# Gated attention with per-channel decay, then a top-two mixture of experts

A Trainium2 kernel in raw Bass, and a series of changes to it. Each change is traced through the code, then its result is given.

The kernel works on T token rows in G groups of GT = 512: an attention stage fills `x_all` and `u_all`, and `experts` then applies a router and E = 8 expert networks. In `experts` the tensor engine transposes `u_all`, forms the router logits, computes K = 32 hidden blocks per group with `hidden` into four rotating banks of `ps`, and sums them with `back` into banks `Y` and `Y + 1`. The scalar engine evacuates PSUM and applies Silu twice per block in `block_out`, giving `h` and `h_hi`, and the vector engine forms `h_lo` in `low`, picks the two largest gates and accumulates experts in `gather`. The engines are ordered only by semaphores: `h_full`, `h_act`, `h_split` and `y_step` count blocks, and `centred`, `exp_done`, `gates_ready`, `gates_turned` and `gates_t_ready` order the gate computation. Some of these semaphores start with a credit, such as 2 on `h_split` and HR = 4 on `y_step`, which lets the first blocks run ahead.

## The inputs

The reference program's inputs, by name, type and shape:

~~~text
L0_attn_x: float32 [8, 256, 128]
L0_attn_WQ: float32 [1024, 128]
L0_attn_bQ: float32 [1024]
L0_attn_WK: float32 [1024, 128]
L0_attn_bK: float32 [1024]
L0_attn_WV: float32 [1024, 128]
L0_attn_bV: float32 [1024]
L0_attn_WO: float32 [128, 1024]
L0_attn_bO: float32 [128]
L0_attn_Wg: float32 [1024, 128]
L0_attn_bg: float32 [1024]
L0_attn_alpha_logit: float32 [16, 64]
L0_attn_ln_gamma: float32 [128]
L0_attn_ln_beta: float32 [128]
L0_ffn_W1: float32 [8, 512, 128]
L0_ffn_W2: float32 [8, 128, 512]
L0_ffn_Wr: float32 [8, 128]
~~~

## The kernel

This version passes the check below. Parts that the changes do not touch are left out, as marked.

~~~python
from contextlib import ExitStack
import concourse.bass as bass
from concourse import mybir
ALU = mybir.AluOpType
ACT = mybir.ActivationFunctionType
F32 = mybir.dt.float32
F32R = mybir.dt.float32r
I8 = mybir.dt.int8
I32 = mybir.dt.int32
AX = mybir.AxisListType
P = 128
SEQ = 256
D = 128
HEADS, DH = 16, 64
PAIRS = HEADS // 2
CH = HEADS * DH
E, DFF = 8, 512
FB = DFF // P
EPS = 1e-5
GT = 512
LOGIT_MIN = -3.5
LEVELS = [16, 8, 4, 2, 1]
MID, S32, S64, S128 = 0, SEQ, SEQ + SEQ // 2, 2 * SEQ
VER = 5 * SEQ // 2
NEG = -3.0e38
def build(nc, x, w_in, w_out, b_in, b_v, cols, alpha, alpha_row, w1, w2, w_router, out):
    T = x.shape[0]
    NT = T // P
    G = T // GT
    TG = GT // P
    NB = GT // SEQ
    outer = ExitStack()
    with outer:
        def sb(name, shape, dt=F32, ctx=outer):
            return ctx.enter_context(nc.sbuf_tensor(name, shape, dt))
        def sem(name, ctx=outer):
            return ctx.enter_context(nc.semaphore(name))
# ... lines 38 to 52 left out
def attention(nc, sb_, sem_, x, w_in, w_out, b_in, b_v, cols, alpha, alpha_row, w1, w2, w_router,
# ... lines 54 to 56 left out
    with ctx:
        def sb(name, shape, dt=F32):
            return sb_(name, shape, dt, ctx)
        def sem(name):
            return sem_(name, ctx)
# ... lines 62 to 65 left out
        STG, CHUNK = 2, 512
# ... lines 67 to 77 left out
        mask = sb("mask", [P, 1 + len(LEVELS), 3, P], I8)
        xn = sb("xn", [P, GT])
        xn_hi = sb("xn_hi", [P, GT], F32R)
        xn_lo = sb("xn_lo", [P, GT], F32R)
        v_sb = sb("v_sb", [P, TG, CH])
        q_raw = sb("q_raw", [P, GT])
        k_raw = sb("k_raw", [P, GT])
        gate = sb("gate", [P, 2, GT])
        qv = sb("qv", [P, 2, NB, VER])
        kv = sb("kv", [P, 2, NB, VER])
        a_sb = sb("a_sb", [P, NB, 2, 3 * P])
        og = sb("og", [P, GT])
        z = sb("z", [P, TG, D])
        stats = sb("stats", [P, TG, 6])
# ... lines 92 to 99 left out
        eps_col = sb("eps_col", [P, 1])
        og_hi = sb("og_hi", [P, GT], F32R)
        og_lo = sb("og_lo", [P, GT], F32R)
        y_sb = sb("y_sb", [P, GT])
        al_row = v_sb[0:1, TG - 1, :]
        causal = og[:, 0:3 * P].rearrange("p (t q) -> p t q", t=3)
        it = y_sb[:, 0:2 * P].bitcast(I32).rearrange("p (a q) -> p a q", a=2)
        ring = ctx.enter_context(nc.psum_tensor("ring", [P, 2, 512], F32))
        sc = ctx.enter_context(nc.psum_tensor("sc", [P, NB, 2, 512], F32))
        ps_o = ctx.enter_context(nc.psum_tensor("ps_o", [P, 512], F32))
        ps_y = ctx.enter_context(nc.psum_tensor("ps_y", [P, 512], F32))
# ... lines 111 to 161 left out
        FIRST = len(chunks)
# ... lines 163 to 183 left out
        LAST_USES = len(body_uses) + 1
# ... lines 185 to 187 left out
        def use_of(kind, own=True):
            if not own:
                return ahead + start_uses.index(kind)
            return LAST_USES - 1 if kind == ("last_y",) else body_uses.index(kind)
        def full_at(i, g):
            return i // 2 + 1 if g is None else len(start_uses) // 2 + g * (len(body_uses) // 2) + i // 2 + 1
# ... lines 194 to 204 left out
        def _(sp):
            xv = x.rearrange("(t p) d -> p t d", p=P)
            def rows_in(g):
                sp.dma_start(x_all[:, g * TG:(g + 1) * TG, :], xv[:, g * TG:(g + 1) * TG, :])\
                  .then_inc(x0_in if g == 0 else x_loaded, 16)
            rows_in(0)
            small = [(col[:], cols), (bi[:], b_in), (bv[:], b_v.to_broadcast([P, CH])), (al_row, alpha_row),
                     (wr_sb[:], w_router)]
            for n, (src, _, _, c) in enumerate(chunks):
                if n == FIRST:
                    for g in range(1, G):
                        rows_in(g)
                if n in staged and staged.index(n) >= STG:
                    sp.wait_ge(lo_done, staged[staged.index(n) - STG] + 1)
                sp.dma_start(landing[n], src[:, c:c + CHUNK]).then_inc(arrival[n][0], 16)
                if n < len(small):
                    sp.dma_start(*small[n]).then_inc(small_in, 16)
        @block.gpsimd
        def _(pool):
            nc.gpsimd.memset(ident[:], 1.0).then_inc(mask_ready, 1)
            nc.gpsimd.memset(causal, 1.0).then_inc(mask_ready, 1)
            pool.wait_ge(mask_ready, 2)
            nc.gpsimd.affine_select(out=ident[:], in_=ident[:], compare_op=ALU.is_equal, fill=0.0, base=0,
                                    pattern=[[1, P]], channel_multiplier=-1).then_inc(ident_ready, 1)
            for t in (0, 2):
                nc.gpsimd.affine_select(out=causal[:, t, :], in_=causal[:, t, :], compare_op=ALU.is_ge, fill=0.0,
                                        base=0, pattern=[[1, P]], channel_multiplier=-1).then_inc(mask_ready, 1)
            nc.gpsimd.iota(it[:, 0, :], pattern=[[1, P]], base=0, channel_multiplier=0).then_inc(iota_ready, 1)
            nc.gpsimd.iota(it[:, 1, :], pattern=[[0, P]], base=0, channel_multiplier=1).then_inc(iota_ready, 1)
            nc.gpsimd.memset(a_sb[:], 0.0).then_inc(zeros_ready, 1)
            for n, (_, hi, lo, c) in enumerate(chunks):
                h, l = hi[:, c:c + CHUNK], lo[:, c:c + CHUNK]
                if n < FIRST:
                    pool.wait_ge(hi_done, n + 1)
                else:
                    pool.wait_ge(*arrival[n])
                    nc.gpsimd.tensor_copy(h, landing[n]).then_inc(ffn_split, 1)
                    pool.wait_ge(ffn_split, n - FIRST + 1)
                nc.gpsimd.tensor_tensor(l, landing[n], h.bitcast(F32), ALU.subtract).then_inc(lo_done, 1)
        @block.scalar
        def _(act):
            act.dma_start(al[:], alpha).then_inc(al_in, 16)
            def high(n):
                _, hi, _, c = chunks[n]
                act.wait_ge(*arrival[n])
                nc.scalar.activation(hi[:, c:c + CHUNK], landing[n], ACT.Copy).then_inc(hi_done, 1)
            def deviations(g, which):
                act.wait_ge(stats_done, 2 * g + which + 1)
                nc.scalar.activation(std[:], mv[:, :, 1], ACT.Sqrt, bias=eps_col[:, 0:1])\
                  .then_inc(std_done, 1)
            def rows_of(buf, g, t):
                return buf[:, bass.ds(g * TG + t, 1), :].rearrange("p a d -> p (a d)")
            def normalised(dst, src, g, rstd_, shift_):
                act.sem_inc(scale_turn, 1)
                for t in range(TG):
                    last = nc.scalar.activation(dst(t), rows_of(src, g, t), ACT.Identity, bias=shift_[:, t:t + 1],
                                                scale=rstd_[:, t:t + 1])
                return last
            def write_u(g):
                act.wait_ge(scale_ready, 2 * g + 1)
                normalised(lambda t: rows_of(u_all, g, t), x_all, g, rstd, shift).then_inc(u_ready, 1)
            def write_z(g):
                act.wait_ge(scale_ready, 2 * g + 2)
                normalised(lambda t: z[:, t, :], u_all, g, rstd, shift).then_inc(z_ready, 1)
            def filled(i, g):
                act.wait_ge(ring_full[i % 2], full_at(i, g))
                return ring[:, i % 2, :]
            def xn_out(g, i, at):
                src = filled(i, at)
                nc.scalar.activation(xn_hi[:], src, ACT.Identity, bias=col[:, 2:3], scale=col[:, 1:2])
                nc.scalar.activation(xn[:], src, ACT.Identity, bias=col[:, 2:3], scale=col[:, 1:2])\
                  .then_inc(xn_raw, 1)
            def evac_qk(p, g, uses, at):
                for j, dst in enumerate((q_raw, k_raw)):
                    src = filled(uses[j], at)
                    act.wait_ge(ver_ready, 2 * (PAIRS * g + p) + j + 1)
                    nc.scalar.activation(dst[:], src, ACT.Identity, bias=bi[:, j, p:p + 1]).then_inc(raw_ready, 1)
            def evac_gate(p, g, uses, at):
                src = filled(uses[2], at)
                act.wait_ge(og_ready, PAIRS * g + p + 1)
                nc.scalar.activation(gate[:, p % 2, :], src, ACT.Silu, bias=bi[:, 2, p:p + 1])\
                  .then_inc(gate_ready, 1)
            def uses_of(p, own=True):
                return [use_of(("proj", p, j), own) for j in range(3)]
            act.wait_ge(eps_ready, 1)
            nc.scalar.activation(std3[:, 0:1], eps_col[:, 0:1], ACT.Sqrt)
            deviations(0, 0)
# ... lines 292 to 294 left out
            write_z(0)
            act.wait_ge(al_in, 16)
            nc.scalar.activation(pow_up[:, :, 1], al[:], ACT.Sigmoid).then_inc(sig_done, 1)
            for n in range(1, 4):
                high(n)
            act.wait_ge(small_in, 5 * 16)
            xn_out(0, 0, None)
            for n in range(4, FIRST):
# ... lines 303 to 310 left out
            def body(g, last):
                for p in range(3, PAIRS):
                    evac_qk(p, g, uses_of(p), g)
                    evac_gate(p, g, uses_of(p), g)
                    if not last and p in (3, 5):
                        deviations(g + 1, (p - 3) // 2)
                    if not last and p == 4:
                        write_u(g + 1)
                    if not last and p == 6:
                        write_z(g + 1)
                if not last:
                    xn_out(g + 1, use_of(("turn_z", 0), False), g)
                    ahead_uses = uses_of(0, False)
                    evac_qk(0, g + 1, ahead_uses, g)
                act.wait_ge(wo_done, 1 + PAIRS * g + PAIRS)
                nc.scalar.activation(y_sb[:], ps_y[:], ACT.Identity, bias=col[:, 0:1]).then_inc(y_ready, 1)
                if not last:
                    evac_gate(0, g + 1, ahead_uses, g)
                    evac_qk(1, g + 1, uses_of(1), g + 1)
                    evac_gate(1, g + 1, uses_of(1), g + 1)
                    evac_qk(2, g + 1, uses_of(2), g + 1)
                act.wait_ge(stats3_done, g + 1)
                nc.scalar.activation(std3[:], mv3[:, :, 1], ACT.Sqrt, bias=eps_col[:, 0:1]).then_inc(std3_done, 1)
                if not last:
                    evac_gate(2, g + 1, uses_of(2), g + 1)
                act.wait_ge(scale3_ready, g + 1)
                normalised(lambda t: rows_of(u_all, g, t), x_all, g, rstd3, shift3).then_inc(u3_ready, 1)
            with act.Fori(0, G - 1) as g:
                body(g, False)
            body(G - 1, True)
        @block.tensor
        def _(pe):
            def three(dst, w_hi, w_lo, x_hi, x_lo, start=True, stop=True):
                nc.tensor.matmul(dst, w_hi, x_hi, start=start, stop=False)
                nc.tensor.matmul(dst, w_hi, x_lo, start=False, stop=False)
                return nc.tensor.matmul(dst, w_lo, x_hi, start=False, stop=stop)
            def at(i, before=None):
                if before:
                    pe.wait_ge(*before)
                return ring[:, i % 2, :], ring_full[i % 2]
            def turn(dst, full, src):
                for t in range(TG):
                    mm = nc.tensor.transpose(dst[:, t * P:(t + 1) * P], src[:, t * P:(t + 1) * P], ident[:])
                mm.then_inc(full, 1)
            def value(use, bank):
                dst, full = bank
                h, t = divmod(use, TG)
                rows, c = slice(t * P, (t + 1) * P), slice(h * 512, (h + 1) * 512)
                three(dst, xn_hi[:, rows], xn_lo[:, rows], wi_hi[:, 3, c], wi_lo[:, 3, c]).then_inc(full, 1)
            def proj(p, j, bank):
                dst, full = bank
                c = slice(p * P, (p + 1) * P)
                three(dst, wi_hi[:, j, c], wi_lo[:, j, c], xn_hi[:], xn_lo[:]).then_inc(full, 1)
            z_flat = z[:].rearrange("p t d -> p (t d)")
            def body(g, last, levels):
                R = 1 + len(levels)
# ... lines 367 to 375 left out
                def diagonal(p, b, r, c0):
                    h = slice(r * DH, (r + 1) * DH)
                    for t in range(2):
                        mm = nc.tensor.matmul(sc[:, b, r, 2 * t * P:2 * t * P + P],
                                              kv[h, p % 2, b, c0 + t * P:c0 + (t + 1) * P],
                                              qv[h, p % 2, b, c0 + t * P:c0 + (t + 1) * P],
                                              start=True, stop=True)
                    return mm
                def scores(p, b):
                    n = PAIRS * g + p
# ... lines 386 to 389 left out
                    for r in range(2):
                        h = slice(r * DH, (r + 1) * DH)
                        for t in range(2):
                            for L, c in ((32, S32), (64, S64)):
                                for i in range(64 // L):
                                    s0 = c + 64 * t + i * L
                                    key = 2 * L * i
                                    q0 = 2 * t * P + key + L
                                    nc.tensor.matmul(sc[key:key + L, b, r, q0:q0 + L], kv[h, p % 2, b, s0:s0 + L],
                                                     qv[h, p % 2, b, s0:s0 + L], start=True, stop=True)
                        mm = nc.tensor.matmul(sc[:, b, r, P:2 * P], kv[h, p % 2, b, S128:S128 + P],
                                              qv[h, p % 2, b, S128:S128 + P], start=True, stop=True)
                    mm.then_inc(sc_done, 1)
                def finer(p):
                    n = PAIRS * g + p
                    for i, L in enumerate(levels):
                        pe.wait_ge(lv_ready, len(levels) * n + i + 1)
                        for b in range(NB):
                            pe.wait_ge(a_ready, 2 * R * n + 2 * (i + 1) + b + 1)
                            for r in range(2):
                                mm = diagonal(p, b, r, S32)
                            mm.then_inc(sc_done, 1)
                def outs(p):
                    n = PAIRS * g + p
# ... lines 414 to 418 left out
                    for b in range(NB):
# ... lines 420 to 422 left out
                        for r in range(2):
                            nc.tensor.matmul(dst[r * DH:(r + 1) * DH, :], v_sb[:, 2 * b, c[r]],
                                             a_sb[:, b, r, 0:2 * P], start=True, stop=False,
                                             skip_group_check=True)
                        for r in range(2):
                            mm = nc.tensor.matmul(dst[r * DH:(r + 1) * DH, P:2 * P], v_sb[:, 2 * b + 1, c[r]],
                                                  a_sb[:, b, r, 2 * P:3 * P], start=False, stop=True,
                                                  skip_group_check=True)
                        mm.then_inc(out_done, 1)
                def project_out(p):
                    n = PAIRS * g + p
# ... lines 434 to 473 left out
            def groups(levels):
                pe.sem_inc(sc_done, 2 * (1 + len(levels)) + 1)
                with pe.Fori(0, G - 1) as g:
                    body(g, False, levels)
                body(G - 1, True, levels)
            def start_claim(i):
                return at(i, read_by(start_uses[i - 2], 0) if i >= 2 else None)
# ... lines 481 to 487 left out
            for j in range(3):
                pe.wait_ge(lo_done, 2 + j)
                proj(0, j, start_claim(1 + TG + j))
            pe.sem_inc(out_done, 2)
            pe.sem_inc(wo_done, 1)
            pe.wait_ge(narrow_ready, 1)
            small_logit = pe.value_load(narrow[0:1, 0:1], min_val=0, max_val=1)
# ... lines 495 to 499 left out
        def _(dve):
            step = [0]
            def chain(ins):
                step[0] += 1
                ins.then_inc(dve_step, 1)
                dve.wait_ge(dve_step, step[0])
            def rows_of(buf, g, t):
                return buf[:, bass.ds(g * TG + t, 1), :].rearrange("p a d -> p (a d)")
            def moments(src, g, mv_, link):
                dve.sem_inc(norm_turn, 1)
                for t in range(TG):
                    last = nc.vector.bn_stats(stats[:, t, :], rows_of(src, g, t))
                link(last)
                dve.sem_inc(norm_turn, 1)
                for t in range(TG):
                    last = nc.vector.bn_aggr(mv_[:, t, :], stats[:, t, :])
                return last
            def scales(mv_, std_, rstd_, shift_, link):
                link(nc.vector.reciprocal(rstd_[:], std_[:]))
                return nc.vector.scalar_tensor_tensor(out=shift_[:], in0=mv_[:, :, 0], scalar=-1.0, in1=rstd_[:],
                                                      op0=ALU.mult, op1=ALU.mult)
            def rows_a(g, link):
                if link is not chain:
                    dve.wait_ge(z_ready, g)
                moments(x_all, g, mv, link).then_inc(stats_done, 1)
            def rows_b(g, link):
                dve.wait_ge(std_done, 2 * g + 1)
                scales(mv, std, rstd, shift, link).then_inc(scale_ready, 1)
            def rows_c(g, link):
                dve.wait_ge(u_ready, g + 1)
                moments(u_all, g, mv, link).then_inc(stats_done, 1)
# ... lines 531 to 535 left out
            def split_xn(g):
                dve.wait_ge(xn_raw, g + 1)
                nc.vector.tensor_tensor(xn_lo[:], xn[:], xn_hi[:].bitcast(F32), ALU.subtract).then_inc(xn_ready, 1)
            def filled(i, g):
                dve.wait_ge(ring_full[i % 2], full_at(i, g))
                return ring[:, i % 2, :]
            def value_out(use, src):
                h, t = divmod(use, TG)
                c = slice(h * 512, (h + 1) * 512)
                nc.vector.tensor_tensor(v_sb[:, t, c], src, bv[:, c], ALU.add).then_inc(v_ready, 1)
            def doubled(ks):
                for k in ks:
                    a_k = pow_up[:, :, k:k + 1].to_broadcast([P, PAIRS, k])
                    nc.vector.tensor_tensor(pow_up[:, :, k + 1:2 * k + 1], pow_up[:, :, 1:k + 1], a_k, ALU.mult)
                    chain(nc.vector.tensor_tensor(pow_dn[:, :, 128 - 2 * k:128 - k], pow_dn[:, :, 128 - k:128],
                                                  a_k, ALU.mult))
            dve.sem_inc(ver_ready, 2)
            dve.sem_inc(a_ready, 2)
            dve.sem_inc(o_read, 1)
            dve.sem_inc(y_read, 1)
            dve.sem_inc(og_ready, 2)
            nc.vector.memset(eps_col[:], EPS).then_inc(eps_ready, 1)
            nc.vector.memset(pow_up[:, :, 0], 1.0)
# ... lines 559 to 582 left out
            def groups(levels):
                R = 1 + len(levels)
                def decayed(dst, raw, p, odd, tab_mid, tab):
                    def spans(L):
                        return raw[:].rearrange("c (b n o l) -> c b n o l", b=NB, o=2, l=L)[:, :, :, odd, :]
# ... lines 588 to 602 left out
                def up(p, L):
                    return pow_up[:, p:p + 1, 0:L]
                def down(p, L):
                    return pow_dn[:, p:p + 1, P - L:P]
# ... lines 607 to 611 left out
                def versions_k(p, g):
                    n = PAIRS * g + p
                    dve.wait_ge(raw_ready, 2 * n + 2)
                    decayed(kv, k_raw, p, 0, mid_k, down).then_inc(ver_ready, 1)
                def versions(p, g):
                    versions_q(p, g)
                    versions_k(p, g)
                def keep(b, i):
                    m = mask[:, i, :, :].rearrange("p t q -> p (t q)").unsqueeze(1)
                    dve.sem_inc(keep_turn, 1)
                    nc.vector.copy_predicated(a_sb[:, b, :, :], m.to_broadcast([P, 2, 3 * P]),
                                              sc[:, b, :, 0:3 * P]).then_inc(a_ready, 1)
# ... lines 624 to 657 left out
                STEPS = 7
                def body(g, last):
                    done = [0]
                    def link(ins):
                        done[0] += 1
                        ins.then_inc(u_step, 1)
                        dve.wait_ge(u_step, STEPS * g + done[0])
                    for p in range(1, PAIRS):
                        if 2 <= p < PAIRS - 1:
                            versions(p + 1, g)
                        if not last and p in (2, 3, 4, 5):
                            if p == 2:
                                dve.wait_ge(x_loaded, 16 * (G - 1))
                            (rows_a, rows_b, rows_c, rows_d)[p - 2](g + 1, link)
                        masked(p, g)
                        if p < TG:
                            value_out(TG + p, filled(use_of(("v", TG + p)), g))
                        if p == PAIRS - 1 and not last:
                            for t in range(TG):
                                value_out(t, filled(use_of(("v", t), False), g))
                        gated(p, g)
                        if p == PAIRS - 2 and not last:
                            split_xn(g + 1)
                    if not last:
                        versions_q(0, g + 1)
                    src = filled(use_of(("last_y",) if last else ("turn_y",)), g)
                    r = bass.ds(g * TG, TG)
                    nc.vector.tensor_tensor(x_all[:, r, :], src.rearrange("p (t d) -> p t d", t=TG),
                                            x_all[:, r, :], ALU.add).then_inc(y_read, 1)
                    dve.wait_ge(y_read, 1 + g + 1)
                    if not last:
                        first_scores(g + 1)
                    moments(x_all, g, mv3, link).then_inc(stats3_done, 1)
                    if not last:
                        gated(0, g + 1)
                        versions(2, g + 1)
                    dve.wait_ge(std3_done, g + 1)
                    scales(mv3, std3, rstd3, shift3, link).then_inc(scale3_ready, 1)
                    assert done[0] == (2 if last else STEPS), done
# ... lines 697 to 718 left out
                chain(nc.vector.tensor_scalar(test, apart, 32.0, None, ALU.is_ge))
                chain(nc.vector.scalar_tensor_tensor(out=test, in0=apart, scalar=0.0, in1=test,
                                                     op0=ALU.is_equal, op1=ALU.add))
                for t in (0, 2):
                    last = nc.vector.tensor_tensor(mask[:, 0, t, :], test, causal[:, t, :], ALU.mult)
                chain(last)
            small_logit = dve.value_load(narrow[0:1, 0:1], min_val=0, max_val=1)
            before_masks = step[0]
            with dve.If(small_logit):
                general_masks()
                groups(LEVELS)
            with dve.Else():
                step[0] = before_masks
                chain(nc.vector.tensor_copy(mask[:, 0, :, :], causal))
                groups([])
def experts(nc, sb_, sem_, out, x_all, u_all, ident, ffn_w, wr_sb, NT, G, TG):
    T = NT * P
    HR = 4
    K = E * FB
    ctx = ExitStack()
    with ctx:
        def sb(name, shape, dt=F32):
            return sb_(name, shape, dt, ctx)
        def sem(name):
            return sem_(name, ctx)
        xt = sb("xt", [P, T])
        xt_hi = sb("xt_hi", [P, T], F32R)
        xt_lo = sb("xt_lo", [P, T], F32R)
        lg = sb("lg", [P, NT, E])
        ex = sb("ex", [P, NT, E])
        cand = sb("cand", [P, NT, E])
        first = sb("first", [P, NT, E])
        second = sb("second", [P, NT, E])
        rest = sb("rest", [P, NT, E])
        red = sb("red", [P, NT])
        rank = sb("rank", [P, E])
        gates = sb("gates", [P, NT, 64], F32R)
        gates_t = sb("gates_t", [64, T], F32R)
        pick_f = sb("pick_f", [64, E, P])
        pick = sb("pick", [64, E, P], F32R)
        h = sb("h", [P, 2, GT])
        h_hi = sb("h_hi", [P, HR, GT], F32R)
        h_lo = sb("h_lo", [P, HR, GT], F32R)
        gb = sb("gb", [P, 2, GT])
        part = sb("part", [P, GT])
        acc = sb("acc", [P, GT])
        ps = ctx.enter_context(nc.psum_tensor("ps", [P, 8, 512], F32))
        Y, GB, TR = 4, 6, 7
        dve_step2 = sem("dve_step2")
        turned = sem("turned")
        xt_ready = sem("xt_ready")
        xt_high_ready = sem("xt_high_ready")
        xt_split = sem("xt_split")
        logits_done = sem("logits_done")
        centred = sem("centred")
        exp_done = sem("exp_done")
        rank_ready = sem("rank_ready")
        pick_ready = sem("pick_ready")
        pick_split = sem("pick_split")
        gates_ready = sem("gates_ready")
        gates_turned = sem("gates_turned")
        gates_t_ready = sem("gates_t_ready")
        h_full = sem("h_full")
        h_act = sem("h_act")
        h_split = sem("h_split")
        y_step = sem("y_step")
        gb_full = sem("gb_full")
        gb_turn = sem("gb_turn")
        gb_ready = sem("gb_ready")
        y_used = sem("y_used")
        acc_step = sem("acc_step")
        acc_turned = sem("acc_turned")
        out_ready = sem("out_ready")
        out_sent = sem("out_sent")
        block = ctx.enter_context(nc.Block())
        @block.sync
        def _(sp):
            ov = out.rearrange("(t p) d -> p t d", p=P)
            for g in range(G):
                sp.wait_ge(out_ready, g + 1)
                sp.dma_start(ov[:, g * TG:(g + 1) * TG, :], x_all[:, g * TG:(g + 1) * TG, :]).then_inc(out_sent, 16)
            sp.wait_ge(out_sent, 16 * G)
        @block.gpsimd
        def _(pool):
            for e in range(E):
                last = nc.gpsimd.memset(rank[:, e:e + 1], float(E - e))
            last.then_inc(rank_ready, 1)
            nc.gpsimd.memset(pick_f[:], 1.0).then_inc(pick_ready, 1)
            pool.wait_ge(pick_ready, 1)
            for k in range(2):
                rows = slice(32 * k, 32 * k + 32)
                nc.gpsimd.affine_select(out=pick_f[rows, :, :], in_=pick_f[rows, :, :], compare_op=ALU.is_equal,
                                        fill=0.0, base=0, pattern=[[-1, E], [0, P]],
                                        channel_multiplier=1).then_inc(pick_ready, 1)
        LAG = 3
        AHEAD_PE, AHEAD = 4, 6
        @block.scalar
        def _(act):
            def xt_high(g):
                nc.scalar.activation(xt_hi[:, g * GT:(g + 1) * GT], ps[:, g, :], ACT.Copy).then_inc(xt_high_ready, 1)
            for g in range(G):
                act.wait_ge(turned, g + 1)
                if g == 0:
                    xt_high(g)
                nc.scalar.activation(xt[:, g * GT:(g + 1) * GT], ps[:, g, :], ACT.Copy).then_inc(xt_ready, 1)
            def block_out(k, g):
                n = K * g + k
                k = k % K
                act.wait_ge(h_full, n + 1)
                act.wait_ge(h_split, n + 1)
                nc.scalar.activation(h[:, k % 2, :], ps[:, k % HR, :], ACT.Silu).then_inc(h_act, 1)
                act.wait_ge(y_step, n + 1)
                nc.scalar.activation(h_hi[:, k % HR, :], ps[:, k % HR, :], ACT.Silu).then_inc(h_act, 1)
            def gates_out(m):
                act.wait_ge(gb_full, m + 1)
                act.wait_ge(y_used, m + 1)
            def expert_gates(k, g):
                e = k % K // FB
                gates_out(E * g + k // FB)
                nc.scalar.activation(gb[:, e % 2, :], ps[:, GB, :], ACT.Copy).then_inc(gb_ready, 1)
            for k in range(LAG):
                block_out(k, 0)
            act.wait_ge(centred, 1)
            nc.scalar.activation(ex[:], lg[:], ACT.Exp).then_inc(exp_done, 1)
            for k in range(LAG, AHEAD):
                block_out(k, 0)
            for g in range(G):
                act.wait_ge(gates_turned, g + 1)
                nc.scalar.activation(gates_t[:, g * GT:(g + 1) * GT], ps[0:64, (Y + 1, TR)[g % 2], :], ACT.Copy)\
                  .then_inc(gates_t_ready, 1)
            act.sem_inc(gb_ready, 1)
            expert_gates(FB - 1, 0)
            def body(g, last):
                for k in range(AHEAD, K if last else K + AHEAD):
                    block_out(k, g)
                    if k % FB == FB - 1:
                        expert_gates(k, g)
            with act.Fori(0, G - 1) as g:
                body(g, False)
            body(G - 1, True)
        @block.tensor
        def _(pe):
            def three(dst, w_hi, w_lo, x_hi, x_lo, start=True, stop=True):
                nc.tensor.matmul(dst, w_hi, x_hi, start=start, stop=False)
                nc.tensor.matmul(dst, w_hi, x_lo, start=False, stop=False)
                return nc.tensor.matmul(dst, w_lo, x_hi, start=False, stop=stop)
            def cols(g):
                return bass.ds(g * GT, GT)
            def hidden(k, g):
                g = g + k // K
                k = k % K
                e, f = divmod(k, FB)
                three(ps[:, k % HR, :], ffn_w[0][:, e, f, :], ffn_w[1][:, e, f, :], xt_hi[:, cols(g)],
                      xt_lo[:, cols(g)]).then_inc(h_full, 1)
            def spread_gates(k, g):
                g = g + k // K
                e = k % K // FB
                pe.wait_ge(gb_ready, E * g + e + 1)
                pe.sem_inc(gb_turn, 1)
                nc.tensor.matmul(ps[:, GB, :], pick[:, e, :], gates_t[:, cols(g)], start=True, stop=True)\
                  .then_inc(gb_full, 1)
            def back(k, g):
                g = g + k // K
                k = k % K
                e, f = divmod(k, FB)
                if f == 0:
                    pe.wait_ge(y_used, E * g + e + 1)
                pe.wait_ge(h_split, 2 + K * g + k + 1)
                three(ps[:, Y + e % 2, :], ffn_w[2][:, e, f, :], ffn_w[3][:, e, f, :], h_hi[:, k % HR, :],
                      h_lo[:, k % HR, :], start=(f == 0), stop=(f == FB - 1)).then_inc(y_step, 1)
            for g in range(G):
                for t in range(TG):
                    mm = nc.tensor.transpose(ps[:, g, t * P:(t + 1) * P], u_all[:, g * TG + t, :], ident[:])
                mm.then_inc(turned, 1)
            pe.sem_inc(y_step, HR)
            pe.wait_ge(xt_split, 1)
            for k in range(LAG):
                pe.wait_ge(xt_ready, k + 1)
                hidden(k, 0)
            for g in range(G):
                pe.wait_ge(xt_ready, g + 1)
                for t in range(g * TG, (g + 1) * TG):
                    mm = nc.tensor.matmul(ps[:, TR, t * E:(t + 1) * E], xt[:, t * P:(t + 1) * P], wr_sb[:],
                                          start=True, stop=True)
            mm.then_inc(logits_done, 1)
            for k in range(AHEAD_PE):
                hidden(k + LAG, 0)
                back(k, 0)
            pe.wait_ge(gates_ready, 1)
            for g in range(G):
                if g >= 2:
                    pe.wait_ge(gates_t_ready, g - 1)
                for t in range(TG):
                    mm = nc.tensor.transpose(ps[0:64, (Y + 1, TR)[g % 2], t * P:(t + 1) * P],
                                             gates[:, g * TG + t, :].bitcast(F32), ident[:])
                mm.then_inc(gates_turned, 1)
            pe.wait_ge(pick_split, 1)
            spread_gates(FB - 1, 0)
            pe.wait_ge(gates_t_ready, G)
            def body(g, last):
                for k in range(AHEAD_PE, K if last else K + AHEAD_PE):
                    if k + LAG == K:
                        pe.wait_ge(xt_split, G)
                    if k + LAG < K or not last:
                        hidden(k + LAG, g)
                        if (k + LAG) % FB == FB - 1:
                            spread_gates(k + LAG, g)
                    back(k, g)
                pe.wait_ge(acc_step, E * (g + 1))
                for t in range(TG):
                    mm = nc.tensor.transpose(ps[:, TR, t * P:(t + 1) * P], acc[:, t * P:(t + 1) * P], ident[:])
                mm.then_inc(acc_turned, 1)
            with pe.Fori(0, G - 1) as g:
                body(g, False)
            body(G - 1, True)
        @block.vector
        def _(dve):
            step = [0]
            def chain(ins):
                step[0] += 1
                ins.then_inc(dve_step2, 1)
                dve.wait_ge(dve_step2, step[0])
            dve.wait_ge(rank_ready, 1)
            nc.vector.memset(gates[:].bitcast(F32), 0.0)
            dve.wait_ge(pick_ready, 3)
            nc.vector.tensor_copy(pick[:], pick_f[:]).then_inc(pick_split, 1)
            def split_xt(g):
                cols = slice(g * GT, (g + 1) * GT)
                dve.wait_ge(xt_ready, g + 1)
                if g == 0:
                    dve.wait_ge(xt_high_ready, 1)
                else:
                    chain(nc.vector.tensor_copy(xt_hi[:, cols], xt[:, cols]))
                nc.vector.tensor_tensor(xt_lo[:, cols], xt[:, cols], xt_hi[:, cols].bitcast(F32), ALU.subtract)\
                  .then_inc(xt_split, 1)
            def low(k, g):
                n = K * g + k
                k = k % K
                dve.wait_ge(h_act, 2 * n + 2)
                nc.vector.tensor_tensor(h_lo[:, k % HR, :], h[:, k % 2, :], h_hi[:, k % HR, :].bitcast(F32),
                                        ALU.subtract).then_inc(h_split, 1)
            dve.sem_inc(h_split, 2)
            dve.sem_inc(y_used, 2)
            split_xt(0)
            def wide(a):
                return a[:].unsqueeze(2).to_broadcast([P, NT, E])
            ranks = rank[:].unsqueeze(1).to_broadcast([P, NT, E])
            def largest(src, hot):
                chain(nc.vector.tensor_reduce(red[:], src, AX.X, ALU.max))
                chain(nc.vector.tensor_tensor(cand[:], src, wide(red), ALU.is_equal))
                chain(nc.vector.tensor_tensor(cand[:], cand[:], ranks, ALU.mult))
                chain(nc.vector.tensor_reduce(red[:], cand[:], AX.X, ALU.max))
                chain(nc.vector.tensor_tensor(hot[:], cand[:], wide(red), ALU.is_equal))
            for k in range(LAG):
                low(k, 0)
            dve.wait_ge(logits_done, 1)
            logits = ps[:, TR, 0:NT * E].rearrange("p (t e) -> p t e", e=E)
            chain(nc.vector.tensor_reduce(red[:], logits, AX.X, ALU.max))
            nc.vector.tensor_tensor(lg[:], logits, wide(red), ALU.subtract).then_inc(centred, 1)
            dve.wait_ge(centred, 1)
            largest(lg[:], first)
            low(LAG, 0)
            chain(nc.vector.scalar_tensor_tensor(out=rest[:], in0=first[:], scalar=NEG, in1=lg[:], op0=ALU.mult,
                                                 op1=ALU.add))
            largest(rest[:], second)
            chain(nc.vector.tensor_tensor(first[:], first[:], second[:], ALU.add))
            dve.wait_ge(exp_done, 1)
            chain(nc.vector.tensor_tensor(first[:], first[:], ex[:], ALU.mult))
            chain(nc.vector.tensor_reduce(red[:], first[:], AX.X, ALU.add))
            chain(nc.vector.reciprocal(red[:], red[:]))
            chain(nc.vector.tensor_tensor(first[:], first[:], wide(red), ALU.mult))
            chain(nc.vector.tensor_copy(gates[:, :, 0:E], first[:]))
            nc.vector.tensor_tensor(gates[:, :, 32:32 + E], first[:], gates[:, :, 0:E].bitcast(F32),
                                    ALU.subtract).then_inc(gates_ready, 1)
            for k in range(HR, AHEAD):
                low(k, 0)
            for g in range(1, G):
                split_xt(g)
            def gather(g, e):
                m = E * g + e
                dve.wait_ge(y_step, HR + FB * (m + 1))
                dve.wait_ge(gb_ready, 1 + m + 1)
                y = ps[:, Y + e % 2, :]
                if e == 0:
                    nc.vector.tensor_tensor(acc[:], y, gb[:, e % 2, :], ALU.mult).then_inc(y_used, 1)
                    dve.wait_ge(y_used, 2 + m + 1)
                    dve.sem_inc(acc_step, 1)
                else:
                    nc.vector.tensor_tensor(part[:], y, gb[:, e % 2, :], ALU.mult).then_inc(y_used, 1)
                    dve.wait_ge(y_used, 2 + m + 1)
                    nc.vector.tensor_tensor(acc[:], acc[:], part[:], ALU.add).then_inc(acc_step, 1)
                    dve.wait_ge(acc_step, m + 1)
            def body(g, last):
                for k in range(AHEAD, K if last else K + AHEAD):
                    low(k, g)
                    if k % FB == AHEAD % FB:
                        gather(g, (k - AHEAD) // FB)
                if last:
                    gather(g, E - 1)
                dve.wait_ge(acc_turned, g + 1)
                rows = bass.ds(g * TG, TG)
                nc.vector.tensor_tensor(x_all[:, rows, :], ps[:, TR, :].rearrange("p (t d) -> p t d", t=TG),
                                        x_all[:, rows, :], ALU.add).then_inc(out_ready, 1)
            with dve.Fori(0, G - 1) as g:
                body(g, False)
            body(G - 1, True)
def kernel(**inputs):
    import numpy as np
    import concourse.bacc as bacc
    from concourse.bass_utils import run_bass_kernel_spmd
    a = {k.replace("L0_attn_", "").replace("L0_ffn_", ""): np.asarray(v) for k, v in inputs.items()}
    by_channel = lambda v: v.reshape(PAIRS, P).T
    arrays = {
        "x": a["x"].reshape(-1, D),
        "w_in": np.concatenate([a[n].T for n in ("WQ", "WK", "Wg", "WV")], axis=1),
        "w_out": a["WO"].T.reshape(PAIRS, P, D).transpose(1, 0, 2).reshape(P, CH),
        "b_in": np.stack([by_channel(a[n]) for n in ("bQ", "bK", "bg")], axis=1),
        "b_v": a["bV"].reshape(1, CH),
        "cols": np.stack([a["bO"], a["ln_gamma"], a["ln_beta"]], axis=1),
        "alpha": by_channel(a["alpha_logit"].reshape(-1)),
        "alpha_row": a["alpha_logit"].reshape(1, CH),
        "w1": a["W1"].transpose(2, 0, 1).reshape(D, E * DFF),
        "w2": a["W2"].reshape(E, D, FB, P).transpose(3, 0, 2, 1).reshape(P, E * DFF),
        "w_router": a["Wr"].T,
    }
    arrays = {f"in_{k}": np.ascontiguousarray(v) for k, v in arrays.items()}
    nc = bacc.Bacc("TRN2", target_bir_lowering=False, num_devices=1)
    args = [nc.dram_tensor(n, v.shape, mybir.dt.from_np(v.dtype), kind="ExternalInput").ap()
            for n, v in arrays.items()]
    out = nc.dram_tensor("out_0", arrays["in_x"].shape, F32, kind="ExternalOutput").ap()
    build(nc, *args, out)
    r = run_bass_kernel_spmd(nc, [arrays], core_ids=[0])
    return r.results[0]["out_0"].reshape(a["x"].shape)
~~~

## The check

Each version is built for the chip and then run in the instruction-level simulator with its race detector on. The run must end, and the outputs must be finite and agree with the reference within bounds. A version can fail by a data race (a PSUM bank conflict among them), a semaphore race, a deadlock, NaN or inf, wrong values, a read of memory that it has not written, or a refusal by the build. The simulator fills memory that was never written with NaN and refuses most reads of bytes that still belong to an earlier tile.

## Change 1, to the kernel above

~~~diff
--- before.py
+++ after.py
@@ -821,6 +821,8 @@
                 if g == 0:
                     xt_high(g)
                 nc.scalar.activation(xt[:, g * GT:(g + 1) * GT], ps[:, g, :], ACT.Copy).then_inc(xt_ready, 1)
+            act.wait_ge(centred, 1)
+            nc.scalar.activation(ex[:], lg[:], ACT.Exp).then_inc(exp_done, 1)
             def block_out(k, g):
                 n = K * g + k
                 k = k % K
@@ -836,17 +838,15 @@
                 e = k % K // FB
                 gates_out(E * g + k // FB)
                 nc.scalar.activation(gb[:, e % 2, :], ps[:, GB, :], ACT.Copy).then_inc(gb_ready, 1)
-            for k in range(LAG):
-                block_out(k, 0)
-            act.wait_ge(centred, 1)
-            nc.scalar.activation(ex[:], lg[:], ACT.Exp).then_inc(exp_done, 1)
-            for k in range(LAG, AHEAD):
+            for k in range(HR):
                 block_out(k, 0)
             for g in range(G):
                 act.wait_ge(gates_turned, g + 1)
-                nc.scalar.activation(gates_t[:, g * GT:(g + 1) * GT], ps[0:64, (Y + 1, TR)[g % 2], :], ACT.Copy)\
+                nc.scalar.activation(gates_t[:, g * GT:(g + 1) * GT], ps[0:64, (GB, TR)[g % 2], :], ACT.Copy)\
                   .then_inc(gates_t_ready, 1)
             act.sem_inc(gb_ready, 1)
+            for k in range(HR, AHEAD):
+                block_out(k, 0)
             expert_gates(FB - 1, 0)
             def body(g, last):
                 for k in range(AHEAD, K if last else K + AHEAD):
@@ -901,7 +901,8 @@
                     mm = nc.tensor.matmul(ps[:, TR, t * E:(t + 1) * E], xt[:, t * P:(t + 1) * P], wr_sb[:],
                                           start=True, stop=True)
             mm.then_inc(logits_done, 1)
-            for k in range(AHEAD_PE):
+            EARLY = 2
+            for k in range(EARLY):
                 hidden(k + LAG, 0)
                 back(k, 0)
             pe.wait_ge(gates_ready, 1)
@@ -969,18 +970,17 @@
                 chain(nc.vector.tensor_tensor(cand[:], cand[:], ranks, ALU.mult))
                 chain(nc.vector.tensor_reduce(red[:], cand[:], AX.X, ALU.max))
                 chain(nc.vector.tensor_tensor(hot[:], cand[:], wide(red), ALU.is_equal))
-            for k in range(LAG):
-                low(k, 0)
             dve.wait_ge(logits_done, 1)
             logits = ps[:, TR, 0:NT * E].rearrange("p (t e) -> p t e", e=E)
             chain(nc.vector.tensor_reduce(red[:], logits, AX.X, ALU.max))
             nc.vector.tensor_tensor(lg[:], logits, wide(red), ALU.subtract).then_inc(centred, 1)
             dve.wait_ge(centred, 1)
             largest(lg[:], first)
-            low(LAG, 0)
+            low(0, 0)
             chain(nc.vector.scalar_tensor_tensor(out=rest[:], in0=first[:], scalar=NEG, in1=lg[:], op0=ALU.mult,
                                                  op1=ALU.add))
             largest(rest[:], second)
+            low(1, 0)
             chain(nc.vector.tensor_tensor(first[:], first[:], second[:], ALU.add))
             dve.wait_ge(exp_done, 1)
             chain(nc.vector.tensor_tensor(first[:], first[:], ex[:], ALU.mult))
@@ -990,10 +990,12 @@
             chain(nc.vector.tensor_copy(gates[:, :, 0:E], first[:]))
             nc.vector.tensor_tensor(gates[:, :, 32:32 + E], first[:], gates[:, :, 0:E].bitcast(F32),
                                     ALU.subtract).then_inc(gates_ready, 1)
-            for k in range(HR, AHEAD):
+            for k in range(2, HR):
                 low(k, 0)
             for g in range(1, G):
                 split_xt(g)
+            for k in range(HR, AHEAD):
+                low(k, 0)
             def gather(g, e):
                 m = E * g + e
                 dve.wait_ge(y_step, HR + FB * (m + 1))
~~~

The change moves the Exp ahead of block_out, reorders the low and block_out calls around the gate work, copies gates_t from GB and TR, and shortens the tensor engine's early loop to EARLY. Two things are to be checked: whether each gates transpose writes the ps bank that its gates_t copy reads, and whether the tensor engine issues hidden and back for every block before body starts at AHEAD_PE.

The tensor engine still transposes the gates into `ps[0:64, (Y + 1, TR)[g % 2], ...]`, banks 5 and 7. The scalar engine now copies from `(GB, TR)[g % 2]`, banks 6 and 7. For g = 0 the transpose fills bank 5, `gates_turned` reaches 1, and the copy reads bank 6.

Until then `hidden` has written banks 0 to 3, `back` bank 4, the logits bank 7, and the opening transposes banks 0 to G - 1, short of bank 6 for T up to 3072. `spread_gates`, at such T the only writer of `GB`, comes after the transposes and waits for `gb_ready`, which is raised behind the copies. In the attention stage `ring` takes 2 banks, `sc` 4, then `ps_o` bank 6. The copy therefore reads bytes that are still `ps_o`'s.

The early loop has EARLY = 2 trips and issues `hidden` up to block 4 and `back` for blocks 0 and 1. `body` starts at k = 4 with `hidden(7)`, so `hidden` of 5 and 6 and `back` of 2 and 3 are missing. This second fault comes later, because `pe.wait_ge(gates_t_ready, G)` holds `body` behind the copies.

Verdict: it reads memory that it has not written, or goes out of bounds.

Result: the version read memory that it had not written, or went out of bounds.

~~~text
RuntimeError: Attempt to read data for psum tensor ps (id: 5) accessed memory that's potentially conflicting with
  - ps_o (line 109, 
~~~

## Change 2, to the kernel above

~~~diff
--- before.py
+++ after.py
@@ -821,6 +821,8 @@
                 if g == 0:
                     xt_high(g)
                 nc.scalar.activation(xt[:, g * GT:(g + 1) * GT], ps[:, g, :], ACT.Copy).then_inc(xt_ready, 1)
+            act.wait_ge(centred, 1)
+            nc.scalar.activation(ex[:], lg[:], ACT.Exp).then_inc(exp_done, 1)
             def block_out(k, g):
                 n = K * g + k
                 k = k % K
@@ -836,11 +838,7 @@
                 e = k % K // FB
                 gates_out(E * g + k // FB)
                 nc.scalar.activation(gb[:, e % 2, :], ps[:, GB, :], ACT.Copy).then_inc(gb_ready, 1)
-            for k in range(LAG):
-                block_out(k, 0)
-            act.wait_ge(centred, 1)
-            nc.scalar.activation(ex[:], lg[:], ACT.Exp).then_inc(exp_done, 1)
-            for k in range(LAG, AHEAD):
+            for k in range(HR):
                 block_out(k, 0)
             for g in range(G):
                 act.wait_ge(gates_turned, g + 1)
@@ -901,7 +899,8 @@
                     mm = nc.tensor.matmul(ps[:, TR, t * E:(t + 1) * E], xt[:, t * P:(t + 1) * P], wr_sb[:],
                                           start=True, stop=True)
             mm.then_inc(logits_done, 1)
-            for k in range(AHEAD_PE):
+            EARLY = 2
+            for k in range(EARLY):
                 hidden(k + LAG, 0)
                 back(k, 0)
             pe.wait_ge(gates_ready, 1)
@@ -909,16 +908,18 @@
                 if g >= 2:
                     pe.wait_ge(gates_t_ready, g - 1)
                 for t in range(TG):
-                    mm = nc.tensor.transpose(ps[0:64, (Y + 1, TR)[g % 2], t * P:(t + 1) * P],
+                    mm = nc.tensor.transpose(ps[0:64, (GB, TR)[g % 2], t * P:(t + 1) * P],
                                              gates[:, g * TG + t, :].bitcast(F32), ident[:])
                 mm.then_inc(gates_turned, 1)
+            for k in range(EARLY, AHEAD_PE):
+                hidden(k + LAG, 0)
+                back(k, 0)
+            pe.wait_ge(gates_t_ready, G)
             pe.wait_ge(pick_split, 1)
             spread_gates(FB - 1, 0)
-            pe.wait_ge(gates_t_ready, G)
+            pe.wait_ge(xt_split, G)
             def body(g, last):
                 for k in range(AHEAD_PE, K if last else K + AHEAD_PE):
-                    if k + LAG == K:
-                        pe.wait_ge(xt_split, G)
                     if k + LAG < K or not last:
                         hidden(k + LAG, g)
                         if (k + LAG) % FB == FB - 1:
@@ -969,18 +970,17 @@
                 chain(nc.vector.tensor_tensor(cand[:], cand[:], ranks, ALU.mult))
                 chain(nc.vector.tensor_reduce(red[:], cand[:], AX.X, ALU.max))
                 chain(nc.vector.tensor_tensor(hot[:], cand[:], wide(red), ALU.is_equal))
-            for k in range(LAG):
-                low(k, 0)
             dve.wait_ge(logits_done, 1)
             logits = ps[:, TR, 0:NT * E].rearrange("p (t e) -> p t e", e=E)
             chain(nc.vector.tensor_reduce(red[:], logits, AX.X, ALU.max))
             nc.vector.tensor_tensor(lg[:], logits, wide(red), ALU.subtract).then_inc(centred, 1)
             dve.wait_ge(centred, 1)
             largest(lg[:], first)
-            low(LAG, 0)
+            low(0, 0)
             chain(nc.vector.scalar_tensor_tensor(out=rest[:], in0=first[:], scalar=NEG, in1=lg[:], op0=ALU.mult,
                                                  op1=ALU.add))
             largest(rest[:], second)
+            low(1, 0)
             chain(nc.vector.tensor_tensor(first[:], first[:], second[:], ALU.add))
             dve.wait_ge(exp_done, 1)
             chain(nc.vector.tensor_tensor(first[:], first[:], ex[:], ALU.mult))
@@ -990,10 +990,12 @@
             chain(nc.vector.tensor_copy(gates[:, :, 0:E], first[:]))
             nc.vector.tensor_tensor(gates[:, :, 32:32 + E], first[:], gates[:, :, 0:E].bitcast(F32),
                                     ALU.subtract).then_inc(gates_ready, 1)
-            for k in range(HR, AHEAD):
+            for k in range(2, HR):
                 low(k, 0)
             for g in range(1, G):
                 split_xt(g)
+            for k in range(HR, AHEAD):
+                low(k, 0)
             def gather(g, e):
                 m = E * g + e
                 dve.wait_ge(y_step, HR + FB * (m + 1))
~~~

The change moves the Exp ahead of block_out, splits the tensor engine's early loop around the gates transposes, sends those to GB and TR, and reorders the low calls. Two things are to be checked: whether block_out runs once for every block below AHEAD before the scalar engine's body starts, and whether each gates_t copy reads the ps bank that its transpose wrote.

The scalar engine calls `block_out` for `range(HR)`, blocks 0 to 3, and its `body` starts at AHEAD = 6. Blocks 4 and 5 have no call, so `h_act` stops at 8 while `low(4, 0)` waits for 10. `h_split` then stops at 2 + 4 = 6, and both `block_out(6, 0)` and `back(4, 0)` need 7. These two waits would never end, but they lie behind the gates copies on the scalar engine and behind `pe.wait_ge(gates_t_ready, G)` on the tensor engine.

The copies come first. The transposes now write `(GB, TR)[g % 2]`, banks 6 and 7, while the copy into `gates_t` still reads `(Y + 1, TR)[g % 2]`, banks 5 and 7. At g = 0 `gates_turned` reaches 1 for bank 6, and the copy reads bank 5.

Bank 5 has no write in `experts` by then: `hidden` uses 0 to 3, `back` of blocks 0 to 3 uses bank 4, and the opening transposes use 0 to G - 1, below 5 for T up to 2560. In the attention stage `ring` takes banks 0 and 1 and `sc` banks 2 to 5. The copy reads bytes left from `sc`.

Verdict: it reads memory that it has not written, or goes out of bounds.

Result: the version read memory that it had not written, or went out of bounds.

~~~text
RuntimeError: Attempt to read data for psum tensor ps (id: 5) accessed memory that's potentially conflicting with
  - sc (line 108, 
~~~

## Change 3, to the kernel above

~~~diff
--- before.py
+++ after.py
@@ -810,7 +810,7 @@
                 nc.gpsimd.affine_select(out=pick_f[rows, :, :], in_=pick_f[rows, :, :], compare_op=ALU.is_equal,
                                         fill=0.0, base=0, pattern=[[-1, E], [0, P]],
                                         channel_multiplier=1).then_inc(pick_ready, 1)
-        LAG = 3
+        LAG = 2
         AHEAD_PE, AHEAD = 4, 6
         @block.scalar
         def _(act):
@@ -821,6 +821,8 @@
                 if g == 0:
                     xt_high(g)
                 nc.scalar.activation(xt[:, g * GT:(g + 1) * GT], ps[:, g, :], ACT.Copy).then_inc(xt_ready, 1)
+            act.wait_ge(centred, 1)
+            nc.scalar.activation(ex[:], lg[:], ACT.Exp).then_inc(exp_done, 1)
             def block_out(k, g):
                 n = K * g + k
                 k = k % K
@@ -836,17 +838,15 @@
                 e = k % K // FB
                 gates_out(E * g + k // FB)
                 nc.scalar.activation(gb[:, e % 2, :], ps[:, GB, :], ACT.Copy).then_inc(gb_ready, 1)
-            for k in range(LAG):
-                block_out(k, 0)
-            act.wait_ge(centred, 1)
-            nc.scalar.activation(ex[:], lg[:], ACT.Exp).then_inc(exp_done, 1)
-            for k in range(LAG, AHEAD):
+            for k in range(HR):
                 block_out(k, 0)
             for g in range(G):
                 act.wait_ge(gates_turned, g + 1)
-                nc.scalar.activation(gates_t[:, g * GT:(g + 1) * GT], ps[0:64, (Y + 1, TR)[g % 2], :], ACT.Copy)\
+                nc.scalar.activation(gates_t[:, g * GT:(g + 1) * GT], ps[0:64, (GB, TR)[g % 2], :], ACT.Copy)\
                   .then_inc(gates_t_ready, 1)
             act.sem_inc(gb_ready, 1)
+            for k in range(HR, AHEAD):
+                block_out(k, 0)
             expert_gates(FB - 1, 0)
             def body(g, last):
                 for k in range(AHEAD, K if last else K + AHEAD):
@@ -890,18 +890,17 @@
                 for t in range(TG):
                     mm = nc.tensor.transpose(ps[:, g, t * P:(t + 1) * P], u_all[:, g * TG + t, :], ident[:])
                 mm.then_inc(turned, 1)
-            pe.sem_inc(y_step, HR)
-            pe.wait_ge(xt_split, 1)
-            for k in range(LAG):
-                pe.wait_ge(xt_ready, k + 1)
-                hidden(k, 0)
             for g in range(G):
                 pe.wait_ge(xt_ready, g + 1)
                 for t in range(g * TG, (g + 1) * TG):
                     mm = nc.tensor.matmul(ps[:, TR, t * E:(t + 1) * E], xt[:, t * P:(t + 1) * P], wr_sb[:],
                                           start=True, stop=True)
             mm.then_inc(logits_done, 1)
-            for k in range(AHEAD_PE):
+            pe.sem_inc(y_step, HR)
+            pe.wait_ge(xt_split, 1)
+            for k in range(LAG):
+                hidden(k, 0)
+            for k in range(LAG):
                 hidden(k + LAG, 0)
                 back(k, 0)
             pe.wait_ge(gates_ready, 1)
@@ -909,16 +908,18 @@
                 if g >= 2:
                     pe.wait_ge(gates_t_ready, g - 1)
                 for t in range(TG):
-                    mm = nc.tensor.transpose(ps[0:64, (Y + 1, TR)[g % 2], t * P:(t + 1) * P],
+                    mm = nc.tensor.transpose(ps[0:64, (GB, TR)[g % 2], t * P:(t + 1) * P],
                                              gates[:, g * TG + t, :].bitcast(F32), ident[:])
                 mm.then_inc(gates_turned, 1)
+            for k in range(LAG, AHEAD_PE):
+                hidden(k + LAG, 0)
+                back(k, 0)
+            pe.wait_ge(gates_t_ready, G)
             pe.wait_ge(pick_split, 1)
             spread_gates(FB - 1, 0)
-            pe.wait_ge(gates_t_ready, G)
+            pe.wait_ge(xt_split, G)
             def body(g, last):
                 for k in range(AHEAD_PE, K if last else K + AHEAD_PE):
-                    if k + LAG == K:
-                        pe.wait_ge(xt_split, G)
                     if k + LAG < K or not last:
                         hidden(k + LAG, g)
                         if (k + LAG) % FB == FB - 1:
@@ -969,18 +970,17 @@
                 chain(nc.vector.tensor_tensor(cand[:], cand[:], ranks, ALU.mult))
                 chain(nc.vector.tensor_reduce(red[:], cand[:], AX.X, ALU.max))
                 chain(nc.vector.tensor_tensor(hot[:], cand[:], wide(red), ALU.is_equal))
-            for k in range(LAG):
-                low(k, 0)
             dve.wait_ge(logits_done, 1)
             logits = ps[:, TR, 0:NT * E].rearrange("p (t e) -> p t e", e=E)
             chain(nc.vector.tensor_reduce(red[:], logits, AX.X, ALU.max))
             nc.vector.tensor_tensor(lg[:], logits, wide(red), ALU.subtract).then_inc(centred, 1)
             dve.wait_ge(centred, 1)
             largest(lg[:], first)
-            low(LAG, 0)
+            low(0, 0)
             chain(nc.vector.scalar_tensor_tensor(out=rest[:], in0=first[:], scalar=NEG, in1=lg[:], op0=ALU.mult,
                                                  op1=ALU.add))
             largest(rest[:], second)
+            low(1, 0)
             chain(nc.vector.tensor_tensor(first[:], first[:], second[:], ALU.add))
             dve.wait_ge(exp_done, 1)
             chain(nc.vector.tensor_tensor(first[:], first[:], ex[:], ALU.mult))
@@ -990,10 +990,12 @@
             chain(nc.vector.tensor_copy(gates[:, :, 0:E], first[:]))
             nc.vector.tensor_tensor(gates[:, :, 32:32 + E], first[:], gates[:, :, 0:E].bitcast(F32),
                                     ALU.subtract).then_inc(gates_ready, 1)
-            for k in range(HR, AHEAD):
+            for k in range(2, HR):
                 low(k, 0)
             for g in range(1, G):
                 split_xt(g)
+            for k in range(HR, AHEAD):
+                low(k, 0)
             def gather(g, e):
                 m = E * g + e
                 dve.wait_ge(y_step, HR + FB * (m + 1))
~~~

The change sets LAG to 2, places the logits and the Exp before the first hidden blocks, moves the even gates transposes to GB, and reorders the early block_out, low and back calls to match. Two things are to be checked: whether centred is incremented without needing any h_act from block_out, and whether the gates_t copies finish reading GB before spread_gates writes it.

Before its increment of `centred` the vector engine now waits for `rank_ready`, `pick_ready`, `xt_ready`, `xt_high_ready`, `logits_done` and its own `dve_step2`. The tensor engine raises `logits_done` after the opening transposes and G waits on `xt_ready`; its first `hidden` and `back` come later. The scalar engine supplies `xt_ready` from copies that stand before `act.wait_ge(centred, 1)`. None of these waits counts `h_act`, so the Exp is released. `low(0, 0)` and `low(1, 0)` follow `centred`, and their `h_act` of 2 and 4 comes from `block_out` 0 and 1, for which `h_split` starts at 2.

Even gates transposes and their copies both use `GB`, odd ones `TR`. For g >= 2 `pe.wait_ge(gates_t_ready, g - 1)` holds a transpose until copy g - 2, the last reader of that bank, is complete. Then `pe.wait_ge(gates_t_ready, G)` stands before `spread_gates(FB - 1, 0)`. Each of the G copies carries one increment, and the Trainium skill's page "PSUM — Partial Sum Buffer" states that an increment attached to an engine instruction fires on its completion. Every such copy's read of `GB` thus ends before `spread_gates` first writes it.

Verdict: it passes the check.

Result: the version passed the check.

## Change 4, on top of change 3

~~~diff
--- before.py
+++ after.py
@@ -810,7 +810,7 @@
                 nc.gpsimd.affine_select(out=pick_f[rows, :, :], in_=pick_f[rows, :, :], compare_op=ALU.is_equal,
                                         fill=0.0, base=0, pattern=[[-1, E], [0, P]],
                                         channel_multiplier=1).then_inc(pick_ready, 1)
-        LAG = 2
+        LAG = 3
         AHEAD_PE, AHEAD = 4, 6
         @block.scalar
         def _(act):
@@ -890,17 +890,19 @@
                 for t in range(TG):
                     mm = nc.tensor.transpose(ps[:, g, t * P:(t + 1) * P], u_all[:, g * TG + t, :], ident[:])
                 mm.then_inc(turned, 1)
+            pe.sem_inc(y_step, HR)
+            pe.wait_ge(xt_split, 1)
+            for k in range(LAG):
+                pe.wait_ge(xt_ready, k + 1)
+                hidden(k, 0)
             for g in range(G):
                 pe.wait_ge(xt_ready, g + 1)
                 for t in range(g * TG, (g + 1) * TG):
                     mm = nc.tensor.matmul(ps[:, TR, t * E:(t + 1) * E], xt[:, t * P:(t + 1) * P], wr_sb[:],
                                           start=True, stop=True)
             mm.then_inc(logits_done, 1)
-            pe.sem_inc(y_step, HR)
-            pe.wait_ge(xt_split, 1)
-            for k in range(LAG):
-                hidden(k, 0)
-            for k in range(LAG):
+            EARLY = 2
+            for k in range(EARLY):
                 hidden(k + LAG, 0)
                 back(k, 0)
             pe.wait_ge(gates_ready, 1)
@@ -911,7 +913,7 @@
                     mm = nc.tensor.transpose(ps[0:64, (GB, TR)[g % 2], t * P:(t + 1) * P],
                                              gates[:, g * TG + t, :].bitcast(F32), ident[:])
                 mm.then_inc(gates_turned, 1)
-            for k in range(LAG, AHEAD_PE):
+            for k in range(EARLY, AHEAD_PE):
                 hidden(k + LAG, 0)
                 back(k, 0)
             pe.wait_ge(gates_t_ready, G)
~~~

The change sets LAG to 3, returns the first LAG hidden calls to before the router logits, and splits the early hidden and back calls around the gates transposes at EARLY. Two things are to be checked: whether hidden(k, 0) writes its ps bank only after the xt copies have read it, and whether each hidden(k + LAG, 0) follows both block_out reads of the block previously in its bank.

The xt copies read bank g and raise `xt_ready` to g + 1, in order on the scalar engine's FIFO queue. `hidden(k, 0)` for k = 0, 1, 2 writes bank k behind `pe.wait_ge(xt_ready, k + 1)`, so copy k has ended. Bank 0 has a second reader, `xt_high(0)`. It precedes copy 0 in the same queue, and `pe.wait_ge(xt_split, 1)` also covers it, since `split_xt(0)` waits for `xt_high_ready`. Bank 3 takes its first hidden block from `hidden(3, 0)`, after the logits loop has waited for `xt_ready` at G.

`hidden(3, 0)` finds no earlier block in its bank. `hidden(4, 0)` reuses bank 0 behind `back(0, 0)`, which waits for `h_split` at 3. The credit is 2, so `low(0, 0)` has run, and it waited for `h_act` at 2, both reads of block 0. `hidden(5, 0)` stands behind `back(1, 0)`, `h_split` 4 and `h_act` 4; `hidden(6, 0)` behind `back(2, 0)`, 5 and 6.

These waits are served: `low` 0 and 1 run before `gates_ready`. `back(2, 0)` comes after the gates transposes, and `low` 2 and 3 wait only for the `h_act` of `block_out` 2 and 3, ahead of the copies.

Verdict: it passes the check.

Result: the version passed the check.
